# A change to a kernel

A Trainium2 kernel in raw Bass. Each change is traced through the code before it is run; then its result is given, and at the end why.

## The inputs

From the reference program:

~~~python
kernel_name = 'mk_prb_d1_jaxref_r4_85c1eb'
~~~

The reference program's inputs, by name, type and shape:

~~~text
L0_attn_x: float32 [4, 512, 512]
L0_attn_w_in: float32 [512, 2320]
L0_attn_conv_w: float32 [1280, 4]
L0_attn_conv_b: float32 [1280]
L0_attn_dt_bias: float32 [16]
L0_attn_A_log: float32 [16]
L0_attn_D: float32 [16]
L0_attn_norm_w: float32 [1024]
L0_attn_w_out: float32 [1024, 512]
L0_ffn_W1: float32 [2048, 512]
L0_ffn_W2: float32 [512, 2048]
L0_ffn_W3: float32 [2048, 512]
~~~

## The kernel

This version passes the check below. Parts that the changes do not touch are left out, as marked.

~~~python
import numpy as np
import concourse.bass as bass
from concourse import mybir
from contextlib import ExitStack
FP32, FP16, BF16, I32 = mybir.dt.float32, mybir.dt.float16, mybir.dt.bfloat16, mybir.dt.int32
ALU, ACT, AX = mybir.AluOpType, mybir.ActivationFunctionType, mybir.AxisListType
P = 128
NB, L, D = 4, 512, 512
KD = D // P
E, NH, HD, NS = 1024, 16, 64, 128
QE = E // P
CONV = E + 2 * NS
MC, MZ = CONV // P, E // P
TAPS = 4
NC = L // P
HF = 2048
JF = HF // P
# ... lines 18 to 20 left out
NT = MC + MZ + 2 * JF
PARTS, W2R = 5, 4
AHEAD = 3
FREE_BANK = 3
DT = 2 * E + 2 * NS
B_TILE, C_TILE = QE, QE + 1
CONV_ORDER = [B_TILE, C_TILE] + list(range(QE))
G0 = 4
N_FRONT = MC + MZ
G1_PIECES = ((4, 8), (8, 12), (12, 16), (16, 18))
RING = (("1", 0), ("3", 0), ("1", 1), ("3", 1), ("1", 2), ("3", 2), ("1", 3), ("3", 3))
NRING = 5
RING_AT = {key: n for n, key in enumerate(RING)}
# ... lines 34 to 45 stand in the diff
    "S": (6, 12, 20, 27),
    "R": (8, 16, 24, 35),
    "E": (None, 6, 14, 22),
    "Y": (6, 14, 22, 32),
    "N": (8, 16, 24, 34),
    "Q": (8, 16, 24, 34),
    "V": (10, 18, 26, 36),
    "W": (12, 20, 28, 38),
}
PREP_AT = {"LN": 35, "XT": 40, "DT": 41, "SUM": 48}
# ... lines 56 to 62 stand in the diff
def make_schedule(b):
    tiles = [(k, j) for j in range(JF) for k in "AU"] + [("G", j) for j in range(JF)]
# ... lines 65 to 69 left out
    else:
        for f in FRONT:
            if f == "P":
                seq += tiles[n:n + 2]
                n += 2
            else:
# ... lines 76 to 88 stand in the diff
        seq.append(item)
    return seq + tiles[n:] + [("OUT", 0)]
WEIGHTS, EVICTED = ("C", "Z", "A", "U"), ("C", "Z", "A", "U", "H")
SCHEDULES = [make_schedule(b) for b in range(NB)]
STREAMS = [[key for key in s if key[0] in WEIGHTS] for s in SCHEDULES]
POS = [{key: n for n, key in enumerate(s)} for s in STREAMS]
# ... lines 95 to 105 left out
def make_tanhs(b):
    stream, keys = STREAMS[b], []
    for n, key in enumerate(stream):
        keys += [key] * (key[0] in "ZA") + [stream[n - 1]] * (n > 0 and stream[n - 1][0] == "C")
    return keys
TANH_KEYS = [make_tanhs(b) for b in range(NB)]
# ... lines 112 to 117 stand in the diff
    def at(self, nb, i):
        assert nb * self.per_batch + self.start + i >= 0
        return nb * self.per_batch + (self.start + i + 1)
class Steps:
    def __init__(self, sem):
        self.sem, self.n = sem, 0
    def step(self, ins):
        ins.then_inc(self.sem, 1)
        self.n += 1
        return self.n
def build(nc, x, w_in, w_dt, w1, w3, w2, w_out, conv_w, conv_b, dt_bias, a_log, d_cols, norm_w, consts, out):
# ... lines 129 to 134 left out
    with ctx:
        def sb(name, shape, dt=FP32):
            return ctx.enter_context(nc.sbuf_tensor(name, shape, dt))
        def sem(name):
            return ctx.enter_context(nc.semaphore(name))
        con = sb("con", [P, 4 * P])
        ident, tri_le, tri_gt, ones = (con[:, i * P:(i + 1) * P] for i in range(4))
# ... lines 142 to 148 left out
        dtb, nega, dcol, nw = sb("dtb", [P, NH]), sb("nega", [P, NH]), sb("dcol", [P, QE]), sb("nw", [P, QE])
        IN0, IN1, W13, WO, W2 = range(5)
        scl, inv, total = sb("scl", [P, 5]), sb("inv", [P, 5]), sb("total", [P, 5])
        half = sb("half", [P, 5])
        row_sq = sb("row_sq", [P, 40])
        SQ_G0, SQ_G1, SQ_WO, SQ_13, SQ_W2 = 0, 4, 9, 18, 23
        nws = sb("nws", [P, QE])
# ... lines 156 to 162 stand in the diff
            a = arena[:, used[0]:used[0] + words]
            used[0] += words
            return a if dt == FP32 else a.bitcast(dt)
        def cut(v, n):
            return v.rearrange("p (a b) -> p a b", a=n)
        def at(start, words):
            return arena[:, start:start + words]
        hid_at = used[0]
        hid_hi, hid_lo = cut(view(JF * L // 2, FP16), JF), cut(view(JF * L // 2, FP16), JF)
        XT = cut(view(MC * L), MC)
        gz = cut(view(MZ * L), MZ)
        csbc_at = used[0]
        csbc, Eb = cut(view(NH * P), NH), cut(view(NH * P), NH)
        Xdt_at = used[0]
        Xdt, Xdec, ecsb, state, t1, XD, y = (view(E) for _ in range(7))
        Bs, Gm = view(P), view(P)
# ... lines 179 to 185 stand in the diff
        raw_at = used[0]
        raw = [cut(view(KD * P), KD) for _ in range(2)]
        parts = [view(KD * P, FP16) for _ in range(PARTS)]
        part_hi = [cut(v[:, 0:KD * P], KD) for v in parts]
        part_lo = [cut(v[:, KD * P:2 * KD * P], KD) for v in parts]
# ... lines 191 to 193 left out
        hs_at = used[0]
# ... lines 195 to 198 left out
        xraw = cut(view(NC * D), NC)
        racc_at = used[0]
        racc = cut(view(NC * D), NC)
        xr_at = used[0]
# ... lines 203 to 209 left out
        rstd, nmr, rp1, nmr_cur, rp1_cur = (view(NC) for _ in range(5))
        assert used[0] <= arena_words
        TILE = KD * P
        CHUNK = 4 * TILE
        staged = at(hid_at, 2 * G0 * TILE + 8 * TILE).rearrange("p (n c) -> p n c", c=TILE)
        ring = [at(csbc_at, CHUNK), at(csbc_at + CHUNK, CHUNK)] + [at(Xdt_at + k * CHUNK, CHUNK) for k in range(3)]
        spare_at = Xdt_at + 3 * CHUNK
# ... lines 217 to 225 stand in the diff
        wo_junk = at(yl_at, D // 2).bitcast(BF16)
        raws = [raw[0], raw[1]] + [cut(at(w2s_at + s * D, D), KD) for s in range(W2R)]
        def front_raw(p):
            return raw[p] if p < 2 else staged[:, p - 2, :].rearrange("p (k m) -> p k m", k=KD)
        def raw_tile(p):
            return front_raw(p) if p < N_FRONT else raws[(p - N_FRONT) % RAWS]
        ps = ctx.enter_context(nc.psum_tensor("ps", [P, 8 * L], FP32))
        def bank(i, n=1):
# ... lines 234 to 240 stand in the diff
        d_mid = [sem(f"d_mid{i}") for i in range(2)]
# ... lines 242 to 244 left out
        d_wst = [sem(f"d_wst{i}") for i in range(PARTS)]
        d_parts = [sem(f"d_parts{i}") for i in range(PARTS)]
# ... lines 247 to 249 left out
        sq_g0, sq_g1, sq_w2, sq_wo = sem("sq_g0"), sem("sq_g1"), sem("sq_w2"), sem("sq_wo")
        guards = sem("guards")
        sum_g0, sum_g1, sum_w2, sum_wo = sem("sum_g0"), sem("sum_g1"), sem("sum_w2"), sem("sum_wo")
# ... lines 253 to 259 stand in the diff
        signals = []
# ... lines 261 to 263 left out
        w_hi = signal("w_hi", NT)
        w_lo = signal("w_lo", NT)
# ... lines 266 to 269 left out
        xt_done = signal("xt_done", MC, 1)
# ... lines 271 to 286 left out
        xd_ok = signal("xd_ok", NC)
# ... lines 288 to 297 left out
        diag_read = signal("diag_read", NC, 1)
# ... lines 299 to 305 left out
        mamba_evac = signal("mamba_evac", NC, 1)
        ln_ok = signal("ln_ok", 1)
        xn_ok = signal("xn_ok", NC)
        pe_xt = signal("pe_xt", NC)
        xh_ok = signal("xh_ok", NC)
        xl_ok = signal("xl_ok", NC)
# ... lines 312 to 329 left out
        def group(p):
            return IN0 if p < G0 else IN1 if p < N_FRONT else W13
# ... lines 332 to 336 left out
        def load_raw(sp, p):
            q = p - N_FRONT
            if q >= RAWS:
                sp.wait_ge(w_lo.sem, w_lo.at(0, p - RAWS))
            elif q < 2:
# ... lines 342 to 350 stand in the diff
            sp.dma_start(h_raw[j % W2R], w2_mid[:, j, :]).then_inc(d_h[j % W2R], 16)
        def store_parts(sp, p):
            sp.wait_ge(w_lo.sem, w_lo.at(0, p))
            sp.dma_start(w_parts[POS[1][STREAMS[0][p]]], parts[p % PARTS]).then_inc(d_wst[p % PARTS], 16)
        def load_parts(sp, g):
            sp.wait_ge(tile_done.sem, tile_done.at(0, g - PARTS))
# ... lines 357 to 364 left out
        def load_ring(sp, n):
# ... lines 366 to 373 left out
            sp.dma_start(ring[n % NRING].rearrange("p (n c) -> p n c", n=4),
                         src[4 * k:4 * k + 4].rearrange("n p c -> p n c")).then_inc(d_ring[n % NRING], 16)
        @block.sync
        def _(sp):
# ... lines 378 to 380 left out
            sp.sem_inc(d_out, 1)
# ... lines 382 to 403 stand in the diff
                        if NT <= g < NB * NT:
                            load_parts(sp, g)
                    if kind == "K":
                        for n in range(NRING + 2 * i, min(NRING + 2 * i + 2, len(RING))):
                            load_ring(sp, n)
                    elif kind == "F":
                        sp.wait_ge(f_out_ok, i + 1)
                        sp.dma_start(w2_mid[i * 8:(i + 1) * 8].rearrange("a j d -> (a j) d"), w2m[i % 2]).then_inc(d_mid[i % 2], 16)
                    elif kind == "HL":
                        sp.wait_ge(esub_ok.sem, esub_ok.at(0, NC - 1))
                        for s in range(2):
                            sp.wait_ge(d_mid[s], 16 * (JF // 2))
                        for j in range(W2R):
                            load_h(sp, j)
                    elif kind == "H":
                        if i + W2R < JF:
                            load_h(sp, i + W2R)
                        sp.wait_ge(evac.sem, evicted(0, (kind, i)))
# ... lines 422 to 427 stand in the diff
                            sp.wait_ge(wo_l, QE)
                        sp.wait_ge(pe_xt.sem, pe_xt.at(b, NC - 1))
                        sp.dma_start(xraw, x[b + 1].rearrange("(t p) d -> p t d", p=P)).then_inc(d_xraw, 16)
                    elif kind == "U" and i >= JF - W2R and b > 0:
                        if b == 1 and i == JF - W2R:
                            for s in range(W2R):
                                sp.wait_ge(d_w2st[s], 16 * (JF // W2R))
# ... lines 435 to 441 left out
            sp.wait_ge(d_out, NB * NC * 16 + 1)
        def three(out_ap, lhs, rhs, n):
            for i in range(n):
                for s, (a, c) in enumerate(((0, 0), (0, 1), (1, 0))):
                    ins = nc.tensor.matmul(out_ap, lhs(i, a), rhs(i, c), start=(i == 0 and s == 0),
# ... lines 447 to 458 stand in the diff
        def pe_dt_proj(pe, nb):
            if nb == 0:
                pe.wait_ge(wdt_l, 1)
            pe.wait_ge(xl_ok.sem, xl_ok.at(nb, NC - 1))
            xs, ws = (xh, xl), (wdt_hi, wdt_lo)
            for t in range(NC):
                ins = three(bank(6)[:, t * NH:(t + 1) * NH], lambda k, a: xs[a][:, k, t * P:(t + 1) * P],
                            lambda k, c: ws[c][:, k, :], KD)
            ins.then_inc(pe_dt.sem, 1)
        def pe_cumsums(pe, nb):
# ... lines 469 to 472 left out
            for t in range(NC):
                ins = nc.tensor.matmul(bank(6)[0:NH, t * P:(t + 1) * P], av[:, t * NH:(t + 1) * NH], tri_le,
# ... lines 475 to 479 left out
        def _(pe):
# ... lines 481 to 487 left out
            for b in range(NB):
# ... lines 489 to 500 left out
                            pe.wait_ge(evac.sem, evicted(0, ("H", JF - 1)))
# ... lines 502 to 513 left out
                for kind, i in SCHEDULES[b]:
# ... lines 515 to 518 left out
                    elif kind == "G1S":
                        pe.wait_ge(scale_g0, 1)
                        pe.wait_ge(sq_g1, len(G1_PIECES))
                        pe_norm(pe, SQ_G1, SQ_G1 + 5, sum_g1)
                    elif kind == "K":
                        pe.wait_ge(scale_g1, 1)
                        pe.wait_ge(ones16_ok, 1)
                        if i > 0:
                            pe.wait_ge(k_read, i)
# ... lines 528 to 550 stand in the diff
                            pe.wait_ge(scale_w2, 1)
                        else:
                            pe.wait_ge(evac.sem, evicted(0, ("H", i - 1)))
                        pe.wait_ge(d_h[i % W2R], 16 * (i // W2R + 1))
                        nc.tensor.matmul(bank(4), had_b, h_raw[i % W2R], start=True, stop=True).then_inc(h_done, 1)
                    elif kind == "WOS":
                        pe.wait_ge(k_read, KC)
                        pe.wait_ge(sq_wo, QE)
                        pe_norm(pe, SQ_WO, SQ_WO + 9, sum_wo)
                    elif kind == "T":
# ... lines 561 to 570 left out
                        for q in range(QE):
                            ins = nc.tensor.transpose(bank(4, 2)[:, q * P:(q + 1) * P], XT[:, q, cols], ident)
# ... lines 573 to 576 left out
                    elif kind == "S":
                        pe.wait_ge(bs_ok.sem, bs_ok.at(b, c))
                        pe.wait_ge(gm_ok.sem, gm_ok.at(b, c))
                        if c > 0:
# ... lines 581 to 584 left out
                            for q in range(QE):
                                ins = nc.tensor.matmul(bank(6, 2)[:, q * P:(q + 1) * P], state[:, q * P:(q + 1) * P],
# ... lines 587 to 593 left out
                    elif kind == "Y":
# ... lines 595 to 597 left out
                        for h in range(NH):
                            r, q = HD * (h % 2), h // 2
                            ins = nc.tensor.matmul(bank(6, 2)[r:r + HD, q * P:(q + 1) * P], Xdt[:, h * HD:(h + 1) * HD],
# ... lines 601 to 621 left out
                    elif kind == "G":
                        pe.wait_ge(hid_l.sem, hid_l.at(b, i))
                        if b == 0:
                            pe.wait_ge(evac.sem, evicted(0, ("H", i)))
# ... lines 626 to 628 left out
                        for t in (0, FREE_BANK, 1, 2):
                            if i == 0 and t == FREE_BANK:
                                pe.wait_ge(mamba_evac.sem, mamba_evac.at(b, NC - 2))
                            elif i == 0:
                                pe.wait_ge(evac.sem, evicted(b, STREAMS[b][NT - 1]))
                            for s, (a, d) in enumerate(((0, 0), (0, 1), (1, 0))):
                                ins = nc.tensor.matmul(bank(t), hw[a][:, i, t * P:(t + 1) * P], w2s[i % W2R][:, d, :],
                                                       start=(i == 0 and s == 0), stop=(i == JF - 1 and s == 2),
                                                       skip_group_check=True)
# ... lines 638 to 643 stand in the diff
                    elif kind == "SUM":
                        pe_cumsums(pe, i)
        def act_xn(act, nb):
            act.wait_ge(ln_ok.sem, ln_ok.at(nb, 0))
# ... lines 648 to 655 stand in the diff
        def act_dt(act, steps, nb):
# ... lines 657 to 659 left out
            nc.scalar.activation(de, de, ACT.Exp, scale=-1.0).then_inc(dt_exp.sem, 1)
            act.wait_ge(dt_u.sem, dt_u.at(nb, 0))
            nc.scalar.activation(dl, du, ACT.Ln).then_inc(dt_ln.sem, 1)
        def act_sums(act, steps, nb):
# ... lines 664 to 670 left out
            nc.scalar.activation(csT, bank(6)[0:NH, :], ACT.Copy).then_inc(cst_ok.sem, 1)
            nc.scalar.activation(ecsT, bank(6)[0:NH, :], ACT.Exp).then_inc(ecst_ok.sem, 1)
# ... lines 673 to 676 left out
        @block.scalar
# ... lines 678 to 683 stand in the diff
            def square(junk, w, column, done):
# ... lines 685 to 697 stand in the diff
                else:
                    act.wait_ge(d_raw[(p - N_FRONT) % RAWS], ((p - N_FRONT) // RAWS + 1) * 16)
                    act.wait_ge(scale_13, 1)
                act.wait_ge(tile_done.sem, tile_done.at(0, p - PARTS))
                if p >= PARTS:
# ... lines 703 to 709 stand in the diff
            nc.scalar.activation(nega[:], nega[:], ACT.Exp).then_inc(alog_e, 1)
# ... lines 711 to 717 stand in the diff
                    if n < 2:
                        if b > 0:
                            act.wait_ge(evac.sem, evicted(b - 1, STREAMS[b - 1][NT - 1]))
                        return tb[n % 2]
                    kind, i = TANH_KEYS[b][n - 2]
                    if kind == "C":
                        act.wait_ge(xt_done.sem, xt_done.at(b, C_ORDER[i]))
# ... lines 725 to 727 left out
                def finish(key):
                    kind, i = key
                    p = POS[b][key]
                    src = tile_bank(b, key)
                    if kind == "C":
# ... lines 733 to 738 stand in the diff
                                             bias=cb[:, i:i + 1]).then_inc(acc_ok.sem, 1)
                    elif kind in "ZA":
                        slot = tanh_slot(key)
                        act.wait_ge(tile_done.sem, tile_done.at(b, p))
                        nc.scalar.activation(slot, src, ACT.Tanh, scale=(f_half if kind == "Z" else f_13)[:, 0:1]).then_inc(tanh_ok.sem, 1)
                    else:
# ... lines 745 to 747 left out
                        nc.scalar.activation(hid_hi[:, i, :], hs[i % 2], ACT.Copy).then_inc(hid_h.sem, 1)
# ... lines 749 to 752 left out
                        nc.scalar.activation(slot, acc[C_ORDER[last[1]] % 2], ACT.Tanh).then_inc(tanh_ok.sem, 1)
# ... lines 754 to 787 stand in the diff
                        act.wait_ge(scale_w2, 1)
                        if i < W2R:
                            act.wait_ge(w_lo.sem, w_lo.at(0, NT - 1))
# ... lines 791 to 793 left out
                        nc.scalar.activation(w2s[i % W2R][:, 0, :], bank(4), ACT.Copy, scale=f_had[:, 0:1]).then_inc(had_hi, 1)
# ... lines 795 to 818 left out
                    elif kind == "T":
                        if b == 0 and c == 0:
                            act.wait_ge(k_sums, KC)
                        act.wait_ge(mamba_evac.sem, mamba_evac.at(b, max(c - 2, -1)))
# ... lines 823 to 833 stand in the diff
                    elif kind == "S":
                        if c == 0:
                            act.wait_ge(pe_state.sem, pe_state.at(b, 0))
                            nc.scalar.activation(state, bank(4, 2), ACT.Copy).then_inc(state0_ok.sem, 1)
                    elif kind == "Y":
                        act.wait_ge(ygate_ok.sem, ygate_ok.at(b, c))
                        nc.scalar.activation(t1, y, ACT.Square, accum_out=ssum).then_inc(sq_ok.sem, 1)
# ... lines 841 to 883 left out
        def dve_xl(dve, nb, quarters=range(NC)):
            for t in quarters:
                dve.wait_ge(xh_ok.sem, xh_ok.at(nb, t))
                nc.vector.scalar_tensor_tensor(out=xl[:, :, t * P:(t + 1) * P], in0=xt_bank(nb, t).rearrange("p (k n) -> p k n", k=KD),
                                               scalar=XS, in1=xh[:, :, t * P:(t + 1) * P], op0=ALU.mult,
                                               op1=ALU.subtract).then_inc(xl_ok.sem, 1)
# ... lines 890 to 911 left out
        def _(dve):
            steps = Steps(dve_steps)
            nc.vector.memset(row_sq[:], 2.0 ** -60).then_inc(guards, 1)
            def to_scale(n, sums, op):
                v, h = total[:, n:n + 1], half[:, n:n + 1]
                k = steps.step(nc.vector.tensor_reduce(out=v, in_=sums, axis=AX.X, op=op))
                dve.wait_ge(steps.sem, k)
                k = steps.step(nc.vector.tensor_scalar(h.bitcast(I32), v.bitcast(I32), 1, 0x3F800000, ALU.logical_shift_right,
                                                       ALU.bitwise_and))
                dve.wait_ge(steps.sem, k)
                steps.step(nc.vector.tensor_scalar(scl[:, n:n + 1].bitcast(I32), h.bitcast(I32), -1, 204 << 23, ALU.mult, ALU.add))
                k = steps.step(nc.vector.tensor_scalar(inv[:, n:n + 1].bitcast(I32), h.bitcast(I32), 1, 50 << 23, ALU.mult, ALU.add))
# ... lines 924 to 936 stand in the diff
            dve.wait_ge(d_par, 16 * N_PAR)
            steps.step(nc.vector.tensor_scalar(cw[:, B_TILE:, :], cw[:, B_TILE:, :], f_half0[:, 0:1], None, ALU.mult))
            steps.step(nc.vector.tensor_scalar(cw[:, 0:2, :], cw[:, 0:2, :], f_half0[:, 0:1], None, ALU.mult))
# ... lines 940 to 953 stand in the diff
            dve.wait_ge(d_con, 16)
            steps.step(nc.vector.tensor_scalar(cmean[:], ones[:, 0:1], 1.0 / E, None, ALU.mult))
            nc.vector.tensor_copy(ones16, ones).then_inc(ones16_ok, 1)
            dve.wait_ge(alog_e, 1)
            steps.step(nc.vector.tensor_scalar(nega[:], nega[:], -1.0, None, ALU.mult))
            for b in range(NB):
# ... lines 960 to 965 left out
                def finish(key):
# ... lines 967 to 970 left out
                    if kind == "C":
# ... lines 972 to 978 left out
                        for s in range(1, TAPS):
                            ins = nc.vector.scalar_tensor_tensor(out=a[:, s:L], in0=src[:, 0:L - s],
# ... lines 981 to 1003 left out
                steps.step(nc.vector.tensor_copy(nmr_cur, nmr))
                for kind, i in SCHEDULES[b]:
# ... lines 1006 to 1013 stand in the diff
                    elif kind == "G1S":
                        dve.wait_ge(sum_g1, 1)
                        to_scale(IN1, bank(FREE_BANK)[:, 0:5], ALU.add)
# ... lines 1017 to 1025 left out
                    elif kind == "KS":
                        dve.wait_ge(k_read, KC)
                        to_scale(W13, row_sq[:, SQ_13:SQ_13 + KC + 1], ALU.max)
                        k = steps.step(nc.vector.tensor_scalar(f_13[:], inv[:, W13:W13 + 1], 0.5 / XS, None, ALU.mult))
                        dve.wait_ge(steps.sem, k)
# ... lines 1031 to 1037 stand in the diff
                                                               ALU.mult, ALU.mult))
                        dve.wait_ge(steps.sem, k)
                        steps.step(nc.vector.tensor_tensor(f_w2[:], f_w2[:], inv[:, W2:W2 + 1], ALU.mult))
                    elif kind == "H":
                        dve.wait_ge(had_hi, i + 1)
                        nc.vector.scalar_tensor_tensor(out=w2s[i % W2R][:, 1, :], in0=bank(4), scalar=f_had[:, 0:1],
                                                       in1=w2s[i % W2R][:, 0, :], op0=ALU.mult, op1=ALU.subtract).then_inc(evac.sem, 1)
# ... lines 1045 to 1134 left out
        def _(pool):
            for b in range(NB):
                for kind, i in SCHEDULES[b]:
                    c = i
                    if kind == "U":
                        pool.wait_ge(hid_h.sem, hid_h.at(b, i))
                        nc.gpsimd.tensor_tensor(hid_lo[:, i, :], hs[i % 2], hid_hi[:, i, :], ALU.subtract).then_inc(hid_l.sem, 1)
# ... lines 1142 to 1152 stand in the diff
                        pool.wait_ge(sums_ok.sem, sums_ok.at(b, 0))
                        pool.wait_ge(pe_diag.sem, pe_diag.at(b, c - 1))
                        nc.gpsimd.tensor_tensor(Eb, csbc, cs_s[:, c * NH:(c + 1) * NH].unsqueeze(2).to_broadcast([P, NH, P]),
                                                ALU.subtract).then_inc(esub_ok.sem, 1)
                        pool.wait_ge(esub_ok.sem, esub_ok.at(b, c))
# ... lines 1158 to 1163 stand in the diff
                                                    dec[:, c * NH:(c + 1) * NH].unsqueeze(2).to_broadcast([P, NH, HD]),
                                                    ALU.mult).then_inc(xdec_ok.sem, 1)
                    elif kind == "S" and c > 0:
                        pool.wait_ge(t1_ok.sem, t1_ok.at(b, c - 1))
                        pool.wait_ge(xd_ok.sem, xd_ok.at(b, c))
                        nc.gpsimd.tensor_tensor(XD, XD, t1, ALU.add).then_inc(t2_ok.sem, 1)
# ... lines 1170 to 1179 left out
def kernel(L0_attn_x, L0_attn_w_in, L0_attn_conv_w, L0_attn_conv_b, L0_attn_dt_bias, L0_attn_A_log, L0_attn_D,
# ... lines 1181 to 1184 left out
    w_in = np.asarray(L0_attn_w_in)
# ... lines 1186 to 1189 left out
    w2 = np.asarray(L0_ffn_W2).T.reshape(JF, 8, 16, D).transpose(2, 1, 0, 3).reshape(16, P, D)
# ... lines 1191 to 1194 left out
        "w_in": con(tiled(w_in, in_columns)),
# ... lines 1196 to 1214 left out
~~~

## The check

Each version is built for the chip and then run in the instruction-level simulator with its race detector on. The run must end, and the outputs must be finite and agree with the reference within bounds. A version can fail by a data race, a semaphore race, a deadlock, NaN or inf, wrong values, a read of memory that it has not written, or a refusal by the build. The simulator fills memory that was never written with NaN and refuses most reads of bytes that still belong to an earlier tile.

## Change 1, to the kernel above

~~~diff
--- before.py
+++ after.py
@@ -34,12 +34,18 @@
 KC = 4
 RAWS = 6
 RAW_LEAD = 8
-FIRST = ("B G1S C C0 DT C1 Z0 SUM C2 KA0 Z1 C3 K0 KA1 Z2 WOL C4 K1 KA2 Z3 C5 K2 KA3 Z4 C6 K3 KS Z5 C7 Z6 E0 Z7 F0 F1 "
-         "A0").split()
+FIRST = ("B G1Q C C0 G1S C1 Z0 DT C2 KA0 Z1 KA1 C3 Z2 K0 SUM KA2 C4 Z3 K1 KA3 C5 Z4 K2 C6 Z5 K3 KS WOL C7 E0 Z6 Z7 "
+         "F0 F1 F2 F3 A0").split()
+SPLITS = {0: (3,), 3: (4, 5, 6)}
 FRONT = "CZCCZCZCZCZCPCZCZCPZ"
-FIRST_AT = ([("WOQ", q, q // 2 + 1) for q in range(8)] + [("WOS", 0, 6)] + [("WOH", q, q // 2 + 7) for q in range(8)] +
-            [("XL", 0, 14), ("HL", 0, 28), ("W2S", 0, 29)] +
-            [("F", m, 4 * (m // 2) - 2 + m % 2) for m in range(2, JF)] + [("H", j, 30 + j) for j in range(JF)])
+FIRST_AT = ([("WOQ", q, q // 2 + 1) for q in range(8)] + [("WOS", 0, 6)] +
+            [("WOH", q, at) for q, at in enumerate((7, 7, 8, 8, 9, 10, 11, 12))] +
+            [("XL", 0, 15), ("HL", 0, 28), ("W2S", 0, 29)] +
+            [("F", m, at) for m, at in enumerate((2, 4, 6, 8, 10, 12, 14, 16, 18, 20, 22, 24), 4)] +
+            [("H", j, 30 + j) for j in range(JF)])
+STEP_FIRST = {"X": (4, 11, 18, 29), "Y": (7, 14, 22, 32), "N": (9, 16, 24, 34), "Q": (9, 16, 24, 34),
+              "V": (11, 18, 26, 36), "W": (14, 20, 28, 38)}
+PREP_FIRST = {"LN": 28}
 STEP_AT = {
     "T": (3, 7, 17, 26),
     "X": (3, 11, 18, 29),
@@ -56,7 +62,7 @@
 def first_front():
     tokens = []
     for t in FIRST:
-        head = t if t in ("G1S", "KS") or not t[-1].isdigit() else t[:-1]
+        head = t if t in ("G1S", "G1Q", "KS") or not t[-1].isdigit() else t[:-1]
         i = 0 if head == t else int(t[-1])
         tokens.append(("C", B_TILE) if t == "B" else ("C", C_TILE) if t == "C" else (head, i))
     return tokens
@@ -76,13 +82,13 @@
                 seq.append((f, (convs if f == "C" else gates).pop(0)))
             if seq[-1] == ("C", C_TILE):
                 seq.append(("E", 0))
-    steps = [(at, 0, (kind, b + 1)) for kind, at in PREP_AT.items() if b + 1 < NB]
+    steps = [(at if b else PREP_FIRST.get(kind, at), 0, (kind, b + 1)) for kind, at in PREP_AT.items() if b + 1 < NB]
     if b == 0:
         steps += [(at, 0, (kind, i)) for kind, i, at in FIRST_AT]
     elif b + 1 < NB:
         steps.append((12, 0, ("XL", 0)))
     steps += [(at, k, (kind, c)) for k, (kind, places) in enumerate(STEP_AT.items(), 1)
-              for c, at in enumerate(places) if at is not None]
+              for c, at in enumerate(places if b else STEP_FIRST.get(kind, places)) if at is not None]
     for at, _, item in sorted(steps):
         seq += tiles[n:at]
         n = max(n, at)
@@ -112,6 +118,10 @@
 TANH = [{key: n for n, key in enumerate(keys)} for keys in TANH_KEYS]
 NTANH = len(TANH[0])
 C_ORDER = {i: n for n, i in enumerate(CONV_ORDER)}
+def splits_at(p):
+    if p < max(SPLITS):
+        return SPLITS.get(p, ())
+    return SPLITS.get(p, (p + AHEAD,) if p + AHEAD < NT else ())
 class Signal:
     def __init__(self, sem, per_batch, start):
         self.sem, self.per_batch, self.start = sem, per_batch, start
@@ -156,7 +166,7 @@
         pool_mark, first = sb("pool_mark", [P, 1]), sb("first", [P, 1])
         f_in, f_half0, f_half, f_13, f_out, f_w2, f_had = (
             sb(n, [P, 1]) for n in ("f_in", "f_half0", "f_half", "f_13", "f_out", "f_w2", "f_had"))
-        arena_words = 45925
+        arena_words = 45669
         arena = sb("arena", [P, arena_words])
         used = [0]
         def view(words, dt=FP32):
@@ -179,7 +189,6 @@
         sqr, small = view(P), view(8)
         ssum, ytot, yhalf, yscl, yinv, nv, nr, ntmp = (small[:, i:i + 1] for i in range(8))
         row = view(1)
-        w2_junk = view(D // 2, BF16)
         yh = cut(view(E // 2, FP16), QE)
         yl_at = used[0]
         yl = cut(view(E // 2, FP16), QE)
@@ -217,9 +226,10 @@
         ones16 = at(spare_at, P // 2).bitcast(BF16)
         wdt_raw = cut(at(spare_at + P // 2, KD * NH), KD)
         assert P // 2 + KD * NH <= E
-        sq_act = at(xr_at, CHUNK // 2).bitcast(BF16)
-        sq_pool = at(hs_at, CHUNK // 2).bitcast(BF16)
-        w2_raw = [at(hid_at + ((m % 2) * JF // 2 + m // 2) * D, D) for m in range(JF)]
+        sq_act = [at(a, CHUNK // 2).bitcast(BF16) for a in (xr_at, racc_at)]
+        sq_pool = [at(a, CHUNK // 2).bitcast(BF16) for a in (hs_at, racc_at + CHUNK // 2)]
+        w2_pair = [at(hid_at + (k % 2) * JF // 2 * D + k // 2 * 2 * D, 2 * D) for k in range(JF // 2)]
+        w2_raw = [w2_pair[m // 2][:, m % 2 * D:(m % 2 + 1) * D] for m in range(JF)]
         w2m = [at(acc_at + s * D, D) for s in range(2)]
         h_raw = [at(csbc_at + s * D, D) for s in range(W2R)]
         wo_raw = cut(at(xraw_at, QE * D), QE)
@@ -234,7 +244,7 @@
             return ps[:, i * L:(i + n) * L]
         d_con, d_had, d_par = sem("d_con"), sem("d_had"), sem("d_par")
         d_x0 = [sem(f"d_x0_{t}") for t in range(NC)]
-        d_g0, d_wo = sem("d_g0"), sem("d_wo")
+        d_g0, d_wdt, d_wo = [sem("d_g0_0"), sem("d_g0_1")], sem("d_wdt"), sem("d_wo")
         d_g1 = [sem(f"d_g1_{k}") for k in range(len(G1_PIECES))]
         d_ring = [sem(f"d_ring{i}") for i in range(NRING)]
         d_w2r = [sem(f"d_w2r{k}") for k in range(JF // 2)]
@@ -253,7 +263,7 @@
         scale_g0, scale_g1, scale_13, scale_w2, scale_wo = (
             sem(n) for n in ("scale_g0", "scale_g1", "scale_13", "scale_w2", "scale_wo"))
         k_act, k_pool, k_sums, k_read = sem("k_act"), sem("k_pool"), sem("k_sums"), sem("k_read")
-        ones16_ok = sem("ones16_ok")
+        ones16_ok, xn_act = sem("ones16_ok"), sem("xn_act")
         wdt_h, wdt_l, wo_h, wo_l, alog_e = sem("wdt_h"), sem("wdt_l"), sem("wo_h"), sem("wo_l"), sem("alog_e")
         f_done, f_out_ok, h_done, had_hi = (
             sem(n) for n in ("f_done", "f_out_ok", "h_done", "had_hi"))
@@ -342,9 +352,9 @@
                 sp.wait_ge(w_lo.sem, w_lo.at(0, q))
             sp.dma_start(raws[q % RAWS].rearrange("p k m -> p (k m)"), weight_tile(STREAMS[0][p])).then_inc(d_raw[q % RAWS], 16)
         def load_w2_raw(sp, k):
-            sp.wait_ge(w_lo.sem, w_lo.at(0, G0 - 2 + JF // 2 + k))
-            for m in (2 * k, 2 * k + 1):
-                sp.dma_start(w2_raw[m], w2[m]).then_inc(d_w2r[k], 16)
+            sp.wait_ge(w_lo.sem, w_lo.at(0, k + 3 if k % 2 == 0 else k + 10))
+            sp.dma_start(w2_pair[k].rearrange("p (n d) -> p n d", n=2),
+                         w2[2 * k:2 * k + 2].rearrange("n p d -> p n d")).then_inc(d_w2r[k], 16)
         def load_h(sp, j):
             if j >= W2R:
                 sp.wait_ge(h_done, j - W2R + 1)
@@ -382,22 +392,21 @@
             for t in range(NC):
                 sp.dma_start(xraw[:, t, :], x[0, t * P:(t + 1) * P, :]).then_inc(d_x0[t], 16)
             sp.dma_start(at(raw_at, 2 * TILE).rearrange("p (n c) -> p n c", n=2),
-                         w_in[0:2].rearrange("n p c -> p n c")).then_inc(d_g0, 16)
-            sp.dma_start(staged[:, 0:2, :], w_in[2:4].rearrange("n p c -> p n c")).then_inc(d_g0, 16)
-            sp.dma_start(wdt_raw.rearrange("p k h -> p (k h)"), w_dt).then_inc(d_g0, 16)
+                         w_in[0:2].rearrange("n p c -> p n c")).then_inc(d_g0[0], 16)
+            sp.dma_start(staged[:, 0:2, :], w_in[2:4].rearrange("n p c -> p n c")).then_inc(d_g0[1], 16)
             for k, (lo, hi) in enumerate(G1_PIECES):
                 sp.dma_start(staged[:, lo - 2:hi - 2, :], w_in[lo:hi].rearrange("n p c -> p n c")).then_inc(d_g1[k], 16)
+            store_parts(sp, 0)
             for n in range(NRING):
                 load_ring(sp, n)
-            store_parts(sp, 0)
             for b in range(NB):
                 for kind, i in SCHEDULES[b]:
                     if kind in WEIGHTS:
                         p = POS[b][kind, i]
                         if b == 0 and p + 1 < NT:
                             store_parts(sp, p + 1)
-                        if b == 0 and 0 <= p + 1 - (G0 - 2 + JF // 2) < JF // 2:
-                            load_w2_raw(sp, p + 1 - (G0 - 2 + JF // 2))
+                        if b == 0 and 9 <= p < 9 + JF // 2:
+                            load_w2_raw(sp, p - 9)
                         if b == 0 and N_FRONT <= p + RAW_LEAD < NT:
                             load_raw(sp, p + RAW_LEAD)
                         g = b * NT + p + PARTS - 1
@@ -422,6 +431,7 @@
                         sp.dma_start(w2_parts[i].rearrange("p (a d) -> p a d", a=2), w2s[i % W2R]).then_inc(d_w2st[i % W2R], 16)
                     elif kind == "WOL":
                         sp.wait_ge(pe_xt.sem, pe_xt.at(0, NC - 1))
+                        sp.wait_ge(k_sums, KC)
                         sp.dma_start(wo_raw, w_out.rearrange("(q p) d -> p q d", p=P)).then_inc(d_wo, 16)
                     elif kind == "XL":
                         if b == 0:
@@ -447,12 +457,12 @@
                                            stop=(i == n - 1 and s == 2))
             return ins
         def xt_bank(nb, t):
-            return bank(6 + t % 2) if nb else bank(4 + t)
+            return bank((6, 7, 5, 6)[t] if nb == 1 else 4 + t)
         def pe_transposes(pe, nb, quarters=range(NC)):
             for t in quarters:
                 pe.wait_ge(xn_ok.sem, xn_ok.at(nb, t))
-                if t >= 2 and nb > 0:
-                    pe.wait_ge(xl_ok.sem, xl_ok.at(nb, t - 2))
+                if nb == 1 and t == 3:
+                    pe.wait_ge(xl_ok.sem, xl_ok.at(nb, 0))
                 for k in range(KD):
                     ins = nc.tensor.transpose(xt_bank(nb, t)[:, k * P:(k + 1) * P], xraw[:, t, k * P:(k + 1) * P], ident)
                 ins.then_inc(pe_xt.sem, 1)
@@ -528,23 +538,23 @@
                         pe.wait_ge(k_act, i + 1)
                         for k in range(KD):
                             nc.tensor.matmul(bank(FREE_BANK), ones16,
-                                             sq_act.rearrange("p (n k m) -> p n k m", n=4, k=KD)[:, :, k, :],
+                                             sq_act[i % 2].rearrange("p (n k m) -> p n k m", n=4, k=KD)[:, :, k, :],
                                              start=(k == 0), stop=False)
                         pe.wait_ge(k_pool, 4 * (i + 1))
                         for k in range(KD):
                             ins = nc.tensor.matmul(bank(FREE_BANK), ones16,
-                                                   sq_pool.rearrange("p (n k m) -> p n k m", n=4, k=KD)[:, :, k, :],
+                                                   sq_pool[i % 2].rearrange("p (n k m) -> p n k m", n=4, k=KD)[:, :, k, :],
                                                    start=False, stop=(k == KD - 1))
                         ins.then_inc(k_sums, 1)
                     elif kind == "F":
                         to = claim((kind, i))
                         pe.wait_ge(d_had, 16)
-                        pe.wait_ge(d_w2r[i // 2], 32)
+                        pe.wait_ge(d_w2r[i // 2], 16)
                         nc.tensor.matmul(to, had_a, w2_raw[i], start=True, stop=True).then_inc(f_done, 1)
                     elif kind == "W2S":
-                        pe.wait_ge(sq_w2, JF)
+                        pe.wait_ge(sq_w2, JF // 2)
                         pe.wait_ge(xdt_ok.sem, xdt_ok.at(0, NC - 1))
-                        nc.tensor.matmul(bank(4)[:, 0:JF + 1], ones, row_sq[:, SQ_W2:SQ_W2 + JF + 1], start=True,
+                        nc.tensor.matmul(bank(4)[:, 0:JF // 2 + 1], ones, row_sq[:, SQ_W2:SQ_W2 + JF // 2 + 1], start=True,
                                          stop=True).then_inc(sum_w2, 1)
                     elif kind == "H":
                         if i == 0:
@@ -638,6 +648,7 @@
                         ins.then_inc(w2_used.sem, 1)
                     elif kind == "XT":
                         pe.wait_ge(diag_read.sem, diag_read.at(b, NC - 1))
+                        pe.wait_ge(mamba_evac.sem, mamba_evac.at(b, NC - 1))
                         pe_transposes(pe, i)
                     elif kind == "DT":
                         pe_dt_proj(pe, i)
@@ -648,8 +659,8 @@
             for t in range(NC):
                 nc.scalar.activation(xraw[:, t, :], xraw[:, t, :], ACT.Identity, bias=nmr[:, t:t + 1],
                                      scale=rstd[:, t:t + 1]).then_inc(xn_ok.sem, 1)
-        def act_xh(act, nb):
-            for t in range(NC):
+        def act_xh(act, nb, quarters=range(NC)):
+            for t in quarters:
                 act.wait_ge(pe_xt.sem, pe_xt.at(nb, t))
                 nc.scalar.activation(xh[:, :, t * P:(t + 1) * P], xt_bank(nb, t).rearrange("p (k n) -> p k n", k=KD),
                                      ACT.Copy, scale=XS).then_inc(xh_ok.sem, 1)
@@ -678,6 +689,7 @@
         def _(act):
             steps = Steps(act_steps)
             act.dma_start(con[:], consts[:, 0:4 * P]).then_inc(d_con, 16)
+            act.dma_start(wdt_raw.rearrange("p k h -> p (k h)"), w_dt).then_inc(d_wdt, 16)
             for dst, src in ((cw, conv_w), (cb, conv_b), (dtb, dt_bias), (nega, a_log), (dcol, d_cols), (nw, norm_w)):
                 act.dma_start(dst[:], src).then_inc(d_par, 16)
             act.dma_start(hads[:], consts[:, 4 * P:6 * P]).then_inc(d_had, 16)
@@ -685,13 +697,17 @@
                 nc.scalar.activation(junk, w, ACT.Square, accum_out=row_sq[:, column:column + 1]).then_inc(done, 1)
             act.wait_ge(guards, 1)
             nc.scalar.activation(first[:], row_sq[:, SQ_G0 + 3:SQ_G0 + 4], ACT.Square)
-            act.wait_ge(d_g0, 48)
-            square(sq_act[:, 0:2 * TILE], at(raw_at, 2 * TILE), SQ_G0, sq_g0)
+            act.wait_ge(d_g0[0], 16)
+            square(sq_act[0][:, 0:2 * TILE], at(raw_at, 2 * TILE), SQ_G0, sq_g0)
             act.wait_ge(sq_g0, 1)
-            square(sq_act[:, 0:2 * TILE], at(hid_at, 2 * TILE), SQ_G0 + 1, sq_g0)
+            act.wait_ge(d_g0[1], 16)
+            square(sq_act[0][:, 0:2 * TILE], at(hid_at, 2 * TILE), SQ_G0 + 1, sq_g0)
             act.wait_ge(sq_g0, 2)
-            square(sq_act[:, 0:KD * NH], wdt_raw.rearrange("p k h -> p (k h)"), SQ_G0 + 2, sq_g0)
-            act_xh(act, 0)
+            act.wait_ge(d_wdt, 16)
+            square(sq_act[0][:, 0:KD * NH], wdt_raw.rearrange("p k h -> p (k h)"), SQ_G0 + 2, sq_g0)
+            act.wait_ge(ln_ok.sem, ln_ok.at(0, 0))
+            nc.scalar.activation(xraw[:, NC - 1, :], xraw[:, NC - 1, :], ACT.Identity, bias=nmr[:, NC - 1:NC],
+                                 scale=rstd[:, NC - 1:NC]).then_inc(xn_act, 1)
             def split_hi(p):
                 if p < N_FRONT:
                     act.wait_ge(scale_g0 if p < G0 else scale_g1, 1)
@@ -703,7 +719,10 @@
                     act.wait_ge(d_wst[p % PARTS], (p // PARTS) * 16)
                 n = group(p)
                 nc.scalar.activation(part_hi[p % PARTS], raw_tile(p), ACT.Copy, scale=scl[:, n:n + 1]).then_inc(w_hi.sem, 1)
-            for p in range(AHEAD):
+            act_xh(act, 0, (0, 1))
+            split_hi(0)
+            act_xh(act, 0, (2, 3))
+            for p in range(1, AHEAD):
                 split_hi(p)
             nc.scalar.activation(wdt_hi[:], wdt_raw, ACT.Copy, scale=scl[:, IN0:IN0 + 1]).then_inc(wdt_h, 1)
             act.wait_ge(d_par, 16 * N_PAR)
@@ -711,7 +730,7 @@
             for k in range(2):
                 act.wait_ge(d_g1[k], 16)
                 act.wait_ge(sq_g0 if k == 0 else sq_g1, 3 if k == 0 else k)
-                square(sq_act, staged[:, G1_PIECES[k][0] - 2:G1_PIECES[k][1] - 2, :].rearrange("p n c -> p (n c)"), SQ_G1 + k, sq_g1)
+                square(sq_act[0], staged[:, G1_PIECES[k][0] - 2:G1_PIECES[k][1] - 2, :].rearrange("p n c -> p (n c)"), SQ_G1 + k, sq_g1)
             for b in range(NB):
                 def tanh_slot(key):
                     n = TANH[b][key]
@@ -733,6 +752,8 @@
                         n = C_ORDER[i]
                         act.wait_ge(tile_done.sem, tile_done.at(b, p))
                         act.wait_ge(xt_done.sem, xt_done.at(b, max(n - 2, -1)))
+                        if b == 0 and n == 0:
+                            act.wait_ge(scale_g0, 2)
                         if b == 1 and n < 2:
                             act.wait_ge(d_mid[n], 16 * (JF // 2))
                         nc.scalar.activation(acc[n % 2], src, ACT.Identity, scale=cw[:, i, TAPS - 1:TAPS],
@@ -754,34 +775,35 @@
                 for kind, i in SCHEDULES[b]:
                     c = i
                     if kind in WEIGHTS:
-                        if b == 0 and POS[0][kind, i] + AHEAD < NT:
-                            split_hi(POS[0][kind, i] + AHEAD)
+                        if b == 0:
+                            for p in splits_at(POS[0][kind, i]):
+                                split_hi(p)
                         finish((kind, i))
-                    elif kind == "G1S":
+                    elif kind == "G1Q":
                         for k in range(2, len(G1_PIECES)):
                             act.wait_ge(d_g1[k], 16)
                             act.wait_ge(sq_g1, k)
                             lo, hi = G1_PIECES[k]
-                            square(sq_act[:, 0:(hi - lo) * TILE], staged[:, lo - 2:hi - 2, :].rearrange("p n c -> p (n c)"),
+                            square(sq_act[0][:, 0:(hi - lo) * TILE], staged[:, lo - 2:hi - 2, :].rearrange("p n c -> p (n c)"),
                                    SQ_G1 + k, sq_g1)
                     elif kind == "KA":
                         n = RING_AT["1", i]
                         act.wait_ge(d_ring[n % NRING], 16 * (n // NRING + 1))
                         if i == 0:
                             act.wait_ge(sq_g1, len(G1_PIECES))
-                        else:
-                            act.wait_ge(k_sums, i)
-                        nc.scalar.activation(sq_act, ring[n % NRING], ACT.Square).then_inc(k_act, 1)
+                        elif i >= 2:
+                            act.wait_ge(k_sums, i - 1)
+                        nc.scalar.activation(sq_act[i % 2], ring[n % NRING], ACT.Square).then_inc(k_act, 1)
                     elif kind == "F":
-                        act.wait_ge(d_w2r[i // 2], 32)
-                        if i > 0:
-                            act.wait_ge(sq_w2, i)
-                        square(w2_junk, w2_raw[i], SQ_W2 + i, sq_w2)
-                        act.wait_ge(f_done, i + 1)
                         if i == 0:
                             act.wait_ge(xt_done.sem, xt_done.at(0, MC - 1))
                         elif i >= 2:
                             act.wait_ge(d_mid[i % 2], 16 * (i // 2))
+                        if i % 2 == 0:
+                            act.wait_ge(d_w2r[i // 2], 16)
+                            square(w2m[0].bitcast(BF16), w2_pair[i // 2], SQ_W2 + i // 2, sq_w2)
+                            act.wait_ge(sq_w2, i // 2 + 1)
+                        act.wait_ge(f_done, i + 1)
                         nc.scalar.activation(w2m[i % 2], tile_bank(0, (kind, i)), ACT.Copy).then_inc(f_out_ok, 1)
                     elif kind == "H":
                         act.wait_ge(h_done, i + 1)
@@ -823,11 +845,6 @@
                         act.dma_start(xr[c % 2], x[b, c * P:(c + 1) * P, :]).then_inc(d_xr[c % 2], 16)
                         act.wait_ge(pe_b.sem, pe_b.at(b, c))
                         nc.scalar.activation(Bs, bank(6)[:, 0:P], ACT.Copy).then_inc(bs_ok.sem, 1)
-                        act.wait_ge(diag_read.sem, diag_read.at(b, c - 1))
-                        for q in range(QE):
-                            ins = nc.scalar.activation(XD[:, q * P:(q + 1) * P], XT[:, q, c * P:(c + 1) * P], ACT.Copy,
-                                                       scale=dcol[:, q:q + 1])
-                        ins.then_inc(xd_ok.sem, 1)
                     elif kind == "X":
                         act.wait_ge(emin_ok.sem, emin_ok.at(b, c))
                         nc.scalar.activation(Eb, Eb, ACT.Exp).then_inc(eexp_ok.sem, 1)
@@ -924,13 +941,24 @@
                 dve.wait_ge(steps.sem, k)
             dve_ln(dve, steps, 0)
             dve.wait_ge(ln_ok.sem, ln_ok.at(0, 0))
-            for t in range(NC):
+            for t in range(NC - 1):
                 nc.vector.tensor_scalar(xraw[:, t, :], xraw[:, t, :], rstd[:, t:t + 1], nmr[:, t:t + 1], ALU.mult,
                                         ALU.add).then_inc(xn_ok.sem, 1)
+            dve.wait_ge(xn_act, 1)
+            dve.nop().then_inc(xn_ok.sem, 1)
             dve.wait_ge(sum_g0, 1)
             to_scale(IN0, bank(FREE_BANK)[:, 0:4], ALU.add)
             dve.nop().then_inc(scale_g0, 1)
+            def split_lo(p):
+                dve.wait_ge(w_hi.sem, w_hi.at(0, p))
+                n = group(p)
+                nc.vector.scalar_tensor_tensor(out=part_lo[p % PARTS], in0=raw_tile(p), scalar=scl[:, n:n + 1],
+                                               in1=part_hi[p % PARTS], op0=ALU.mult, op1=ALU.subtract).then_inc(w_lo.sem, 1)
             dve_xl(dve, 0, (0, 1))
+            split_lo(0)
+            dve_xl(dve, 0, (2, 3))
+            for p in range(1, AHEAD):
+                split_lo(p)
             steps.step(nc.vector.tensor_scalar(f_in[:], inv[:, IN0:IN0 + 1], 1 / XS, None, ALU.mult))
             k = steps.step(nc.vector.tensor_scalar(f_half0[:], inv[:, IN0:IN0 + 1], 0.5 / XS, None, ALU.mult))
             dve.wait_ge(steps.sem, k)
@@ -940,14 +968,6 @@
             k = steps.step(nc.vector.tensor_scalar(cb[:], cb[:], 0.5, None, ALU.mult))
             dve.wait_ge(steps.sem, k)
             dve.nop().then_inc(scale_g0, 1)
-            dve_xl(dve, 0, (2, 3))
-            def split_lo(p):
-                dve.wait_ge(w_hi.sem, w_hi.at(0, p))
-                n = group(p)
-                nc.vector.scalar_tensor_tensor(out=part_lo[p % PARTS], in0=raw_tile(p), scalar=scl[:, n:n + 1],
-                                               in1=part_hi[p % PARTS], op0=ALU.mult, op1=ALU.subtract).then_inc(w_lo.sem, 1)
-            for p in range(AHEAD):
-                split_lo(p)
             dve.wait_ge(wdt_h, 1)
             nc.vector.scalar_tensor_tensor(out=wdt_lo[:], in0=wdt_raw, scalar=scl[:, IN0:IN0 + 1], in1=wdt_hi[:],
                                            op0=ALU.mult, op1=ALU.subtract).then_inc(wdt_l, 1)
@@ -1006,8 +1026,9 @@
                     c = i
                     if kind in WEIGHTS:
                         p = POS[b][kind, i]
-                        if b == 0 and p + AHEAD < NT:
-                            split_lo(p + AHEAD)
+                        if b == 0:
+                            for q in splits_at(p):
+                                split_lo(q)
                         finish((kind, i))
                         if kind != "C" and p > 1 and STREAMS[b][p - 2][0] == "C":
                             silu_conv(STREAMS[b][p - 2])
@@ -1031,7 +1052,7 @@
                         dve.nop().then_inc(scale_13, 1)
                     elif kind == "W2S":
                         dve.wait_ge(sum_w2, 1)
-                        to_scale(W2, bank(4)[:, 0:JF + 1], ALU.add)
+                        to_scale(W2, bank(4)[:, 0:JF // 2 + 1], ALU.add)
                         nc.vector.tensor_scalar(f_had[:], scl[:, W2:W2 + 1], float(np.float32(1 / np.sqrt(HF))), None,
                                                 ALU.mult).then_inc(scale_w2, 1)
                         k = steps.step(nc.vector.tensor_scalar(f_w2[:], inv[:, W13:W13 + 1], inv[:, W13:W13 + 1], 1 / HID,
@@ -1142,11 +1163,11 @@
                     elif kind == "KA":
                         n = RING_AT["3", i]
                         pool.wait_ge(d_ring[n % NRING], 16 * (n // NRING + 1))
-                        if i > 0:
-                            pool.wait_ge(k_sums, i)
+                        if i >= 2:
+                            pool.wait_ge(k_sums, i - 1)
                         for s in range(4):
                             piece = slice(s * TILE, (s + 1) * TILE)
-                            nc.gpsimd.tensor_tensor(sq_pool[:, piece], ring[n % NRING][:, piece], ring[n % NRING][:, piece],
+                            nc.gpsimd.tensor_tensor(sq_pool[i % 2][:, piece], ring[n % NRING][:, piece], ring[n % NRING][:, piece],
                                                     ALU.mult).then_inc(k_pool, 1)
                     elif kind == "E":
                         pool.wait_ge(d_csbc, (b * NC + (c + 1)) * 16)
@@ -1158,6 +1179,10 @@
                         nc.gpsimd.tensor_tensor(pool_mark[:], ones[:, 0:1], ones[:, 0:1], ALU.mult)
                         nc.gpsimd.tensor_scalar(Eb, Eb, 0.0, -3.0e38, ALU.min, ALU.max).then_inc(emin_ok.sem, 1)
                     elif kind == "T":
+                        pool.wait_ge(xt_done.sem, xt_done.at(b, MC - 1))
+                        pool.wait_ge(diag_read.sem, diag_read.at(b, c - 1))
+                        nc.gpsimd.tensor_tensor(XD.rearrange("p (q l) -> p q l", q=QE), XT[:, 0:QE, c * P:(c + 1) * P],
+                                                dcol[:].unsqueeze(2).to_broadcast([P, QE, P]), ALU.mult).then_inc(xd_ok.sem, 1)
                         if c < NC - 1:
                             pool.wait_ge(xdt_ok.sem, xdt_ok.at(b, c))
                             nc.gpsimd.tensor_tensor(Xdec.rearrange("p (h d) -> p h d", h=NH), Xdt.rearrange("p (h d) -> p h d", h=NH),
~~~

### Trace

1. Hunks in diff order.
   - FIRST, SPLITS and FIRST_AT reorder batch 0. STEP_FIRST and PREP_FIRST give batch 0 its own places; `first_front` knows G1Q; `splits_at` is new.
   - The arena loses 256 words with `w2_junk`.
   - `sq_act`/`sq_pool` become pairs, the second ones in racc. `w2_pair` is new.
   - `d_g0` is split in two, and `d_wdt` and `xn_act` are new.
   - `load_w2_raw`: one DMA per pair, new waits. SP: order of `store_parts(sp, 0)`, and WOL waits `k_sums`.
   - `xt_bank` and `pe_transposes`: banks 6,7,5,6 for nb 1, 4 to 7 otherwise; XT waits `mamba_evac`.
   - K, F and W2S use the pairs and half the W2 columns.
   - ACT: split order, one layer-norm quarter, G1Q, KA, F. XD leaves ACT's T for Pool's T. DVE: xn nop, split order.

2. Space. `w2_junk` was D // 2 = 256 words, and 45925 - 45669 = 256. The new buffers alias existing ones. `w2m[0].bitcast(BF16)` has 1024 elements, the width of `w2_pair[i // 2]`. The sum holds.

3. Split order. Tiles 0 to 2 are split ahead; p=0 gives 3, p=1 and 2 give none, p=3 gives 4, 5, 6, p=4 gives 7, and p=NT-4 gives the last. Each occurs once, in the same order on ACT and DVE. Tile 4 needs `scale_g1`: G1S stands before C1 (p=3), and its last two squares come from G1Q after B. Split 6 needs tile 1 done and stores issued earlier. No cycle is seen.

4. W2 pairs. Staged slot s holds tile s+2. Pair 0 covers slots 0 and 1 (tiles 2, 3) and waits w_lo of tile 3; pair 2 tiles 4, 5 waits 5; pair 1 at word 4096 covers tiles 10, 11 and waits 11; pair 7 covers 16, 17 and waits 17. SP issues pair 7 at p=16, and tile 17 is split at p=14. hid slices 4 to 7 overwrite pairs 2 and 3; U4 is tile 9 and F4 to F7 stand at 2, 4, 6, 8. U8 is tile 17 after F11 at 16; U12 is 25 after F15 at 24. ACT waits `f_done` and `sq_w2` before its later hid write. This closes.

5. F junk. At even i the square overwrites `w2m[0]` after `d_mid[0] >= 16*(i//2)`, so the earlier store has finished; `sq_w2` orders the copy after the square. Row sums take columns 23 to 31, column 31 being the memset guard. Fine.

6. Second square buffers. racc is 2048 words: `sq_act[1]` takes 1024 and `sq_pool[1]` the rest. `wo_raw` (4096 words from xraw_at) covers racc, and SP's new `sp.wait_ge(k_sums, KC)` holds that load back. KA2 waits `k_sums >= 1`, so buffer 0 is free. KA2 needs ring 5, issued at SP's K0, which precedes KA2. Load waits are left out.

7. XD on Pool. XD is the upper half of ring slot 4, read by ACT in KA2. Is Pool ordered behind that? Pool waits `xt_done.at(b, MC - 1)`; the last conv's silu is on DVE after KS, where `dve.wait_ge(k_read, KC)` stands. The chain from `k_sums` back to `k_act` covers it, and `d_par` for dcol was also awaited by DVE. All operands are SBUF fp32, which Pool may read.

8. The xn nop. Three `tensor_scalar`s increment `xn_ok`; then `dve.wait_ge(xn_act, 1)` and `dve.nop().then_inc(xn_ok.sem, 1)`. By the Trainium skill (PSUM page), a nop's increment only waits for dispatch. ACT's quarter starts at the same `ln_ok`, so the nop can count before DVE's third quarter finishes, and PE's `xn_ok.at(0, 2)` could be met early. The other printed scale nops follow a wait on `steps.sem`; this one has no wait on DVE's own work. It is a possible semaphore race, if the simulator does not run the nop in order.

9. nb 1 transposes: t=3 reuses bank 6 after `xl_ok.at(1, 0)`; bank 4 is left to H. For nb 2 and 3 the banks differ, and `mamba_evac` of the last chunk comes first. This closes.

10. Schedule ties in batch 0. Steps sort by `(at, k)`, with k the order in STEP_AT: T is 1, X 2, S 3, R 4, E 5, Y 6. T is not in STEP_FIRST, so T1 stays at 7. Y0 moves from 6 to 7. The sorted list now has (7, 1, T1) before (7, 6, Y0). Before the change Y0 at 6 came ahead of T1. Every engine walks this list, so PE meets T1 before Y0.

11. What T1 and Y0 share. ACT's T copies `bank(6)[:, 0:P]` into Bs after `pe_b`, so that result for chunk 1 goes into bank 6. Y writes `bank(6, 2)[r:r + HD, ...]`, which gives `pe_diag` and then DVE's `diag_read`. With Y0 ahead, PE's bank-6 writer for chunk 1 had to wait for DVE to finish reading Y0's result, that is for `diag_read.at(0, 0)` or something after it, since nothing else orders a PE write behind that read. PE's T waits (561 to 570) are left out, but XT, the printed PE user of bank 6 after a chunk, waits exactly `diag_read`.

12. Follow it. PE stands in T1 on `diag_read.at(0, 0)`. Its producer needs `pe_diag` of chunk 0, issued by PE in Y0, later in the same queue. Pool stands in E1 on `pe_diag.at(b, 0)`. ACT stands in T1 on `pe_b`. DVE has no diagonal to read. Nothing can move. If PE's T1 had no such wait, Y0 would next write bank 6 while ACT reads it for Bs of chunk 1, unordered by any printed line: a bank conflict instead. Neither branch runs clean.

13. Other ties: X1 and V0 at 11 share no printed cycle; W0 at 14 follows WOH's last at 12; LN at 28 uses scratch in left-out lines.

14. Weighing. The T1/Y0 inversion stops PE on every schedule if its bank-6 guard is the needed one, which the passing order required. The nop race of step 8 is earlier but depends on how a nop is modelled. The forecast is a deadlock in batch 0, with a race as the second possibility.

Verdict before the run: it deadlocks (chance of passing: 15 in 100).

### Result

The version failed with a semaphore race.

~~~text
SemaphoreRace: DVE (I-7744) increments semaphore 238:xn_ok from 3 to 4 and is not ordered after PE (I-814)'s wait for it >= 1, which can be met by DVE (I-7740) (incremented it to 1) and also by this update: on hardware the wait may pass after either.
~~~

## Trying a fix

Step 8 found it: I-7744 is the `dve.nop()` taking `xn_ok` from 3 to 4, I-7740 the first quarter's `tensor_scalar`, and I-814 PE's wait for `xn_ok.at(0, 0)`. The nop needs DVE's own three increments behind it, so DVE must wait for `xn_ok` 3.

~~~diff
--- before.py
+++ after.py
@@ -945,4 +945,5 @@
                 nc.vector.tensor_scalar(xraw[:, t, :], xraw[:, t, :], rstd[:, t:t + 1], nmr[:, t:t + 1], ALU.mult,
                                         ALU.add).then_inc(xn_ok.sem, 1)
+            dve.wait_ge(xn_ok.sem, xn_ok.at(0, NC - 2))
             dve.wait_ge(xn_act, 1)
             dve.nop().then_inc(xn_ok.sem, 1)
~~~

`xn_ok.at(0, NC - 2)` is 3, so the nop follows every increment that PE's waits for 1, 2 and 3 count, and ACT's quarter through `xn_act`. The new wait needs only earlier DVE work, so it cannot close a cycle. The other printed scale nops already follow waits on `steps.sem`. The main risk is a hidden second fault: T1 before Y0 in batch 0 may still deadlock or race, depending on left-out PE waits. Chance of passing: 57 in 100.

The patched version deadlocked.

~~~text
DeadlockException: Deadlock detected!
simulate(): machine quiescent with 50 timeline(s) still parked — deadlock:
  core 0 I-1345: parked on DeviceAcquire { device: Engine { engine: PE, component: WAIT_STAGE }, role: OTHER, parts: DeviceParts { mask: 65535, mode: 0 } }
  core 0 I-1345: parked on SemWait { wait: SyncWait { sync_type: semaphore, id: 228, ant_name: Some("diag_read"), wait_mode: sem_ge_imm, wait_value: Some(2), wait_reg: None }, receive_overhead_ns: 29 }
  core 0 I-1346: parked on DeviceAcquire { device: Engine { engine: PE, component: WAIT_STAGE }, role: OTHER, parts: DeviceParts { mask: 65535, mode: 0 } }
  core 0 I-1347: parked on DeviceAcquire { device: Engine { engine: PE, component: WAIT_STAGE }, role: OTHER, parts: DeviceParts { mask: 65535, mode: 0 } }
[cut]
~~~

### A second try, on top of the first

The first try's cause held: the `xn_ok` race is gone and a deadlock that it hid now shows. In the cut message, I-1345 is parked on PE, waiting for `diag_read` >= 2. With `signal("diag_read", NC, 1)`, `diag_read.at(0, 0)` is 0 + (1 + 0 + 1) = 2, so PE wants chunk 0's diagonal read. As steps 10 to 12 of the trace hold, `STEP_FIRST` put Y0 at 7, where `sorted` takes (7, 1, T1) before (7, 6, Y0). The parked wait is likely in PE's left-out T1 lines; DVE can read only what PE issues later, in Y0. Y0 must precede T1 in the list that every engine walks. Y0 at 6 restores that order, as passed before; T1 at 8 would also do, but the moved Y0 is the fault.

~~~diff
--- before.py
+++ after.py
@@ -44,5 +44,5 @@
             [("F", m, at) for m, at in enumerate((2, 4, 6, 8, 10, 12, 14, 16, 18, 20, 22, 24), 4)] +
             [("H", j, 30 + j) for j in range(JF)])
-STEP_FIRST = {"X": (4, 11, 18, 29), "Y": (7, 14, 22, 32), "N": (9, 16, 24, 34), "Q": (9, 16, 24, 34),
+STEP_FIRST = {"X": (4, 11, 18, 29), "Y": (6, 14, 22, 32), "N": (9, 16, 24, 34), "Q": (9, 16, 24, 34),
               "V": (11, 18, 26, 36), "W": (14, 20, 28, 38)}
 PREP_FIRST = {"LN": 28}
~~~

Batch 0 now runs X0, S0, E1, Y0, T1, R0, N0, so `diag_read` reaches 2 before T1 needs it, and Pool's new wait in T1 is met too. No space or count changes. Two inversions remain, X1 before V0 at 11 and Y1 before W0 at 14; no printed line makes either a cycle. A further hidden race there, in LN at 28 or in the new buffers is the main risk. Chance of passing: 66 in 100.

The patched version passed the check.

The run confirms that both faults are gone: the wait for `xn_ok` 3 and Y0 at 6 cure them; the patched version was not run on a chip. It gives up only Y0's later place in batch 0. The second try guessed that PE's parked wait stands in the left-out T1 lines, and the pass fits that. The first edit alone deadlocked, and the second was not run alone. The second try's count of two inversions is too low: for example, E2 now also stands before W0 at 14, and `XL`, moved from 14 to 15, now follows E2 and Y1. The patched version passes with these orders too.

## Why change 1 failed

The deciding rule for the race is in the Trainium skill (PSUM page): a nop runs on the sequencer, which waits only for earlier instructions to be dispatched, so its increment is no completion signal. The wait on `xn_act` covers ACT's quarter alone. Before the change, all four increments came from `tensor_scalar`s and fired on completion.

The values on a chip could be wrong: the nop can count while a DVE quarter is still being written, and PE can then transpose unfinished `xraw`.

The second fault has its own rule: an engine's wait must not need work that stands later in its own queue. Y0 at 6 and T1 at 7 kept to that before the change.

The trace in hindsight. Step 8 quoted the exact line and the right rule, then made the fault hang on "if the simulator does not run the nop in order". The cited rule already denies that order. It also named only the wait for quarter 2, while the unordered nop can meet the very first wait, for 1.

Step 14 ranked the T1/Y0 inversion above the nop, and the verdict named only a deadlock. Both faults were real: the race was reported first, and the deadlock of steps 10 to 12 showed once the race was mended. The `diag_read` guard that step 11 inferred for PE was borne out by the second message, so step 12's alternative of a bank conflict did not arise. Step 13 did not list the tie at 14, where E2 and Y1 now stand before W0; the patched version keeps that order, and X1 before V0 at 11, and passes.

To carry over. When a change puts a semaphore increment on a nop, check each wait that does not count this increment but could be met by it: the nop must be ordered after that wait, or after the increments that the wait counts. Earlier compute instructions on the nop's own engine are not complete merely because they stand before it; a wait for their increments gives the second order. A wait on another engine's semaphore does so only if something that engine has waited for, directly or through other engines, proves them complete. When a change moves places in a sorted schedule, sort the ties by hand and check that no engine's wait needs, directly or through other engines, work that now stands later in its own queue.
